# A change to a kernel

A Trainium2 kernel in raw Bass. Each change is traced through the code before it is run; then its result is given, and at the end why.

## The inputs

From the reference program:

~~~python
kernel_name = 'mk_cond_seq_d2_seqx_r2_331cf4'
~~~

The reference program's inputs, by name, type and shape:

~~~text
x: float32 [4, 1024, 512]
cond_1024: float32 [4, 512]
L0_cond_ln_g: float32 [512]
L0_cond_ln_b: float32 [512]
L0_cond_Wg: float32 [512, 512]
L0_cond_bg: float32 [512]
L0_cond_Wb: float32 [512, 512]
L0_cond_bb: float32 [512]
L0_cond_Wqkv: float32 [1536, 512]
L0_cond_bqkv: float32 [1536]
L0_cond_Wp: float32 [512, 512]
L0_cond_bp: float32 [512]
L0_cond_W1: float32 [2048, 512]
L0_cond_b1: float32 [2048]
L0_cond_W2: float32 [512, 2048]
L0_cond_b2: float32 [512]
L1_cond_g1: float32 [512]
L1_cond_w_ada1: float32 [1024, 512]
L1_cond_b_ada1: float32 [1024]
L1_cond_w_qkv: float32 [1536, 512]
L1_cond_b_qkv: float32 [1536]
L1_cond_w_proj: float32 [512, 512]
L1_cond_b_proj: float32 [512]
L1_cond_g2: float32 [512]
L1_cond_w_ada2: float32 [1024, 512]
L1_cond_b_ada2: float32 [1024]
L1_cond_w_fc1: float32 [2048, 512]
L1_cond_b_fc1: float32 [2048]
L1_cond_w_fc2: float32 [512, 2048]
L1_cond_b_fc2: float32 [512]
~~~

## The kernel

This version passes the check below. Parts that the changes do not touch are left out, as marked.

~~~python
from contextlib import ExitStack
from itertools import islice
import concourse.bass as bass
from concourse import mybir
FP32, BF16, F32R = mybir.dt.float32, mybir.dt.bfloat16, mybir.dt.float32r
ALU = mybir.AluOpType
ACT = mybir.ActivationFunctionType
AX = mybir.AxisListType
P = 128
B, T, D = 4, 1024, 512
H, HD = 16, 32
FF = 2048
TT = T // P
KC = D // P
FC = FF // P
HALF = 512
# ... lines 17 to 29 left out
W_AT = {name: i for i, (name, _, _) in enumerate(TERNARY)}
STREAMS = [("ada1", "ada2"), ("qkv", "proj"), ("fc1",), ("fc2",)]
SHAPES = {"ada1": (2, 2 * D), "ada2": (2, 2 * D), "qkv": (KC, D), "proj": (KC, D), "fc1": (KC, D), "fc2": (KC, D)}
PIECES = [[(W_AT[name], a, c, *SHAPES[name]) for name in names for _, k, n in [TERNARY[W_AT[name]]]
           for a in range(0, k, SHAPES[name][0]) for c in range(0, n, SHAPES[name][1])] for names in STREAMS]
PIECE = 4 * D
VECTORS = [("ln_g", KC), ("ln_b", KC), ("bg", KC), ("bb", KC), ("g1", KC), ("g2", KC), ("b_ada1", 2 * KC), ("b_ada2", 2 * KC)]
ROW = {name: sum(n for _, n in VECTORS[:i]) for i, (name, _) in enumerate(VECTORS)}
ROWS = sum(n for _, n in VECTORS)
class Chain:
    def __init__(self, eng, sem, start=0, total=None):
        self.eng, self.sem, self.start, self.total, self.n = eng, sem, start, total, 0
    def mark(self, ins):
        self.n += 1
        return ins.then_inc(self.sem, 1)
    def wait(self):
        self.eng.wait_ge(self.sem, self.start + self.n)
    def wait_alone(self):
        self.wait()
# ... lines 49 to 71 left out
def prepare(nc, ins, mods, wq, dws):
    Pending.mods, Pending.wq, Pending.dws = mods, wq, dws
    Pending.xq = nc.dram_tensor("xq1", [B, P, TT, D], BF16).ap()
# ... lines 75 to 77 left out
class Attention:
# ... lines 79 to 101 left out
    def __init__(self, nc, ctx, sems, name, scale, out_scale, ident, stage, staged, values, tok, ps, prior=None):
        sb = lambda n, s, d: ctx.enter_context(nc.sbuf_tensor(name + n, s, d))
        sem = lambda n: sems.new(name + n)
        self.nc, self.scale, self.out_scale, self.ident = nc, scale, out_scale, ident
# ... lines 106 to 139 left out
    def buffers(self, nc, sb):
# ... lines 141 to 146 left out
        self.ones = sb("unit", [P, HD], FP32)
# ... lines 148 to 155 left out
    def setup_pool(self, pool):
        ch = Chain(pool, self.s_set)
        def fill(ap, value):
            ch.mark(pool.memset(ap, value))
            ch.wait()
# ... lines 161 to 164 left out
        for u, sums in enumerate((3 * HD, 0)):
            for r in range(0, P, HD):
                if r != sums:
                    ch.mark(pool.affine_select(out=self.fold[:, u, 0:HD], in_=self.fold[:, u, 0:HD], compare_op=ALU.not_equal,
                                               fill=1.0, base=-r, pattern=[[-1, HD]], channel_multiplier=1))
                    ch.wait()
# ... lines 171 to 202 left out
    def first_loads(self, sp, b, some=range(3)):
        for j in some:
            self.load(sp, b, H * b + j, 0, j)
    def run_sp(self, sp, b, late, after, extra=None, ready=None):
        if ready:
            ready()
        def head(i, k, N, ok, steps):
            if ok(k + 3):
                self.load(sp, b, N + 3, i + (k + 3) // NJ, (k + 3) % NJ)
            elif ok(k + 2):
                for j in range(NJ):
                    sp.wait_ge(self.s_load[j], self.LD * NQ * (b + 1))
                late()
# ... lines 216 to 263 left out
    def m_transpose(self, pe, N, u):
        pe.wait_ge(self.s_mlo, N + 1)
        pe.transpose(self.mt_ps[u], self.mh[:, :].bitcast(FP32), self.ident).then_inc(self.s_mt, 1)
# ... lines 267 to 275 left out
    def values_round(self, pe, E, r):
# ... lines 277 to 281 left out
        used = [j for j, n in enumerate(self.SUM_USED) if n == r]
        pe.wait_ge(self.s_exp, CHUNKS * E + max(TT * half + kt for half, kt in self.VALUES[r] if kt != self.SUM) + 1 + self.EXP_CREDIT)
        pe.wait_ge(self.s_sum, 2 * self.PER_HALF * E + used[-1] + 1)
        for c, (half, kt) in enumerate(self.VALUES[r]):
# ... lines 286 to 289 left out
            mm = pe.matmul(self.ot[half % 2][HD * c:HD * (c + 1), :], weights, tile, start=r == rounds[0], stop=r == rounds[-1])
        mm.then_inc(self.s_pv, 1)
    def out_transpose(self, pe, U, u):
        pe.wait_ge(self.s_ots, U + 1 + 1)
        for t in range(4):
            for c in range(P // HD):
                mm = pe.matmul(self.ot[u][HD * c:HD * (c + 1), t * (HD + 1):(t + 1) * (HD + 1)],
                               self.ots[:, u, t * P + HD * c:t * P + HD * (c + 1)], self.fold[:, u, :], start=True, stop=True)
        mm.then_inc(self.s_otr, 1)
# ... lines 299 to 351 left out
    def warm(self, act, b):
        act.wait_ge(self.s_one, b)
        act.activation(self.one[:, :], self.ident[:, 0:1], ACT.Exp).then_inc(self.s_one, 1)
# ... lines 355 to 419 left out
def layer0(nc, ins, mod, x_in, x_out, ss1, ident, ps):
    ctx, sems = ExitStack(), Semaphores(nc)
    with ctx:
        sb = lambda n, s, d: ctx.enter_context(nc.sbuf_tensor("a_" + n, s, d))
        sem = lambda n: sems.new("a_" + n)
# ... lines 425 to 428 left out
        def kept(name, shape, other, wanted):
            at = -(-nc.sbuf_base // 32) * 32
            return keep.enter_context(nc.sbuf_tensor(name, shape, FP32)), nc.alloc_sbuf_tensor_at("a_" + other, wanted, F32R, offset=at)
# ... lines 432 to 435 left out
        stage = Pending.stage = [keep.enter_context(nc.sbuf_tensor(n, [P, KC, T], F32R)) for n in ("qh", "ql", "kh", "kl")]
        s_hi, s_lo = sem("hi"), sem("lo")
        att = Pending.att = Attention(nc, keep, sems, "a_", 1.0, float(D) ** -0.5, ident, stage, (s_hi, s_lo), xv, tok, ps)
# ... lines 439 to 444 left out
        mod_p = sb("mod_p", [P, 2 * B * KC], FP32)
        mod_e = sb("mod_e", [P, 4 * B * KC], FP32)
        mod_t = sb("mod_t", [4 * B * KC, P], FP32)
        cT = sb("cT", [P, KC, B], FP32)
        cqT = sb("cqT", [P, KC, B], BF16)
        cam = sb("cam", [B, 1 + B], FP32)
        cs = sb("cs", [P, 6, B], FP32)
        vT = sb("vT", [P, ROWS], FP32)
        emb = sb("emb", [P, 2, 2 * KC, B], FP32)
        unit = sb("all_one", [P, P], FP32)
        r1 = sb("r1", [P, 2, TT], FP32)
        am1 = sb("am1", [P, 5, TT], FP32)
        dq_t = mod_t[0:TT, :]
        part = sb("part", [P, len(PIECES), max(len(g) for g in PIECES)], FP32)
        inv = sb("inv", [P, len(TERNARY)], FP32)
        late = [t[:, :, :].bitcast(FP32).rearrange("p k t -> p (k t)") for t in stage]
        wp = late[0][:, 0:KC * D].rearrange("p (k n) -> p k n", k=KC)
        mod_r = late[0][:, KC * D:(KC + 2) * D].rearrange("p (i d) -> p i d", i=2)
        bp = late[0][:, (KC + 2) * D:(KC + 3) * D]
        oT = late[1].rearrange("p (k t) -> p k t", k=KC)
        h1 = late[2].rearrange("p (t d) -> p t d", t=TT)
        xn = late[3].rearrange("p (t d) -> p t d", t=TT)
# ... lines 467 to 472 stand in the diff
        rs = [sb(f"rs{i}", [P, TT], FP32) for i in range(2)]
        nm = sb("nm", [P, TT], FP32)
        st1 = sb("st1", [P, TT, 6], FP32)
        s_w, s_late = sem("w_in"), sem("late_in")
        s_x, s_res = sem("x_in"), sem("res_in")
        s_store = sem("store")
        s_vf, s_vt = sem("v_front"), sem("v_tail")
        s_var, s_sd = sem("var"), sem("sd_ok")
        s_z = sem("z")
        s_tr, s_trA, s_trF, s_trG, s_trD = sem("tr"), sem("trA"), sem("trF"), sem("trG"), sem("trD")
        s_nm = sem("nm")
        s_ghi, s_glo, s_ones = sem("w_hi"), sem("w_lo"), sem("ones")
        s_gin, s_gout = [sem(f"w_hi_in{g}") for g in range(5)], [sem(f"w_hi_out{g}") for g in range(5)]
        s_qk, s_next = sem("qk"), sem("next_in")
        s_vp, s_val = sem("vp"), sem("val")
# ... lines 488 to 494 stand in the diff
        s_emb, s_ve, s_mode, s_mte, s_rowse = (sem(n) for n in ("emb", "v_emb", "mod_e", "mod_e_t", "rows_e"))
        s_g1_in, s_sd2, s_v1, s_n1, s_n2 = (sem(n) for n in ("g1_in", "sd2", "v_next", "n1", "n2"))
        s_sc1, s_rnd1, s_q1, s_dq, s_qout = (sem(n) for n in ("sc1", "rnd1", "q1", "dq", "q1_out"))
        s_dqt, s_dqrow = sem("dq_t_ps"), sem("dq_row_ok")
        UN = 2 * KC
        mods, wq, dws = Pending.mods, Pending.wq, Pending.dws
        pflat = att.p[:, :, :].rearrange("p a n -> p (a n)")
        junk = att.ots[:, :, :].rearrange("p u n -> p (u n)").bitcast(BF16)
        piece = lambda b, j: pflat[:, PIECE * j:PIECE * (j + 1)] if b == 0 else pflat[:, 2 * PIECE + j % 2 * PIECE:2 * PIECE + (j % 2 + 1) * PIECE]
        done = lambda b: sum(len(g) for g in PIECES[:b])
        tensors = lambda b: sum(len(s) for s in STREAMS[:b])
        ORDER = lambda b: (0, 1, 2, 3) if b == 0 else (2, 3, 0, 1)
        def ternary(b, j):
# ... lines 508 to 513 left out
        bits = lambda b: [att.vx[1][:, :, :].rearrange("p t d -> p (t d)").bitcast(BF16)] + [buf(b)[:, t, 0:D // 2].bitcast(BF16) for t in range(TT - 1)]
        sums = nc.alloc_sbuf_tensor_at("a_w_hi", [P, 2 * T], F32R, offset=att.sum_at)
        HOMES = [att.q[3][:, :], att.k[3][:, :], sums[:, 0:T], sums[:, T:2 * T]]
        group = lambda g: HOMES[g].rearrange("p (k s c) -> p k s c", k=KC, s=2)
        value_hi = lambda i: HOMES[i].rearrange("p (k n) -> p k n", k=2)
        cut = lambda t, g: t[:, :, 0:2 * D].rearrange("p k (s q c) -> p k s q c", s=2, q=KC)[:, :, :, g, :]
        SD_AT, NORM_AT, LARGEST_AT, SCALE_AT, BITS_AT, DQT_AT, DQROW_AT = 2, 3, 7, 15, 16, 16, 18
        dq_ps = ps[0:TT, 7, P:2 * P]
        OUTS = 16 * (TT + 2)
        SUM_AT = ((4, 5, 6, 7), (None, None, 3, 4), (None, None, 3, 4), (None, None, 3, 4))
        ROUND_AT = ((10, 11, 12, 13),) + ((8, 9, 17, 18),) * 3
        TERN_AT = ((11, 12, 13, 14),) + ((10, 12, 19, 21),) * 3
        TOT_AT, INV_AT = (8, 6, 6, 6), (9, 6, 6, 6)
        EMB_AT, MODE_AT, MTE_AT, ROWSE_AT = 15, 16, 17, 18
        total = lambda i: ps[:, 7, 448 + i:449 + i]
# ... lines 529 to 536 stand in the diff
        table = lambda t, i: t.rearrange("p (b i k) -> p i k b", b=B, i=2)[:, i, :, :]
        mod_col = lambda b, i, k: mod_p[:, 2 * KC * b + KC * i + k:2 * KC * b + KC * i + k + 1]
        UNITS = [(m, c) for q in range(KC) for c in range(2) for m in (q, KC + q)]
        BANKS = (0, 1, 2, 6)
        bank = lambda v: BANKS[v % len(BANKS)]
        PRE = 8
        MT = 20
        HALVES = [(c, k) for c in range(2) for k in range(KC)]
        def batches(eng, front, batch):
            front(0)
            for b in range(B):
                batch(b, b == B - 1)
        with nc.Block() as block:
            @block.sync
            def _(sp):
                def front(b):
                    sp.dma_start(xn, x_in[bass.ds(b * T, T), :].rearrange("(t p) d -> p t d", p=P)).then_inc(s_x, 16)
                def weights(b, some):
                    for j in some:
                        i, a, c, k, n = PIECES[b][j]
                        sp.dma_start(piece(b, j).rearrange("p (k n) -> p k n", k=k),
                                     ins["w_" + TERNARY[i][0]][a * P:(a + k) * P, c:c + n].rearrange("(k p) n -> p k n", p=P)).then_inc(s_wl, 16)
                def store_hi(g):
                    for i in range(2) if g == KC else (g,):
                        sp.wait_ge(s_ghi, (KC if g == KC else 0) + i + 1)
                        sp.dma_start(Pending.w_hi[:, (KC if g == KC else 0) + i, :], HOMES[i].bitcast(FP32)).then_inc(s_gout[g], 16)
                def load_hi(g):
                    for i in range(2) if g == KC else (g,):
# ... lines 565 to 577 stand in the diff
                    weights(0, range(4))
                    sp.wait_ge(s_rows0, 1)
                    sp.dma_start(mod.rearrange("b i (k p) -> (b i k) p", p=P), mod_t[0:2 * B * KC, :]).then_inc(s_mout, 16)
                def quantized(b):
                    if b < B - 1:
                        sp.wait_ge(s_wout, 16 * (2 + done(b + 1) - done(1) + 2))
                        weights(b + 1, (0, 1))
                    for t in range(TT):
                        sp.wait_ge(s_q1, TT * b + t + 1)
                        sp.dma_start(Pending.xq[b, :, t, :], bits(b)[t]).then_inc(s_qout, 16)
                    sp.wait_ge(s_dq, b + 1)
                    sp.dma_start(Pending.dq_col[b, :, :], am1[:, 4, :]).then_inc(s_qout, 16)
                    sp.wait_ge(s_dqrow, b + 1)
                    sp.dma_start(Pending.dq_row[b, :].rearrange("(t p) -> t p", p=P), dq_t).then_inc(s_qout, 16)
                def batch(b, last):
                    def late():
                        if not last:
                            front(b + 1)
                        sp.wait_ge(s_mout, 16)
                        sp.dma_start(h1, x_in[bass.ds(b * T, T), :].rearrange("(t p) d -> p t d", p=P)).then_inc(s_res, 16)
                        sp.dma_start(wp, ins["wpT"].rearrange("(k p) n -> p k n", p=P)).then_inc(s_late, 16)
                        sp.dma_start(mod_r.rearrange("p i d -> p (i d)"),
                                     mod[bass.ds(b, 1), :, :].rearrange("a i d -> a (i d)").broadcast_to([P, 2 * D])).then_inc(s_late, 16)
                        sp.dma_start(bp, rows(ins["bp"], P)).then_inc(s_late, 16)
# ... lines 602 to 624 left out
                    att.run_sp(sp, b, late, after, ready=ready)
# ... lines 626 to 651 left out
            def _(pool):
                pool.memset(unit[:, :], 1.0).then_inc(s_unit, 1)
                pool.wait_ge(s_unit, 1)
# ... lines 655 to 660 left out
                def batch(b, last):
                    if b:
                        shift(b - 1)
                    for n, j in enumerate(ORDER(b)) if b else ():
# ... lines 665 to 668 left out
                    if b == 0:
                        pool.wait_ge(s_rowse, 1)
                        for i in range(2):
                            pool.dma_start(mods[i + 1].rearrange("b i (k p) -> (b i k) p", p=P),
                                           mod_t[2 * B * KC * i:2 * B * KC * (i + 1), :]).then_inc(s_wout, 16)
# ... lines 674 to 680 left out
                    pool.wait_ge(s_val, TT * (b + 1))
                    att.run_pool(pool, b)
                    pool.wait_ge(s_late, 48 * (b + 1))
                    for t in range(TT):
                        pool.wait_ge(s_zt, TT * b + t + 1)
                        pool.tensor_tensor(h1[:, t, :], h1[:, t, :], mod_r[:, 1, :], ALU.add).then_inc(s_hb, 1)
                    if last:
                        shift(b)
                batches(pool, lambda b: None, batch)
                pool.wait_ge(s_wout, 16 * (2 + done(B) - done(1)))
            @block.tensor
            def _(pe):
                def front(b, prior):
                    for n, (c, k) in enumerate(HALVES):
# ... lines 695 to 700 stand in the diff
                        for i in range(4):
                            mm = pe.transpose(ps[:, n, i * P:(i + 1) * P], xn[:, 4 * c + i, k * P:(k + 1) * P], ident)
                        mm.then_inc(s_tr, 1)
                def token_scales(b):
# ... lines 705 to 724 stand in the diff
                    att.credits_pe(pe)
                def batch(b, last):
                    def ready(g, i):
                        if b == 0:
                            pe.wait_ge((s_ghi, s_glo)[i], KC + 2 if g == KC else g + 1)
                        elif i == 0:
                            pe.wait_ge(s_gin[g], (32 if g == KC else 16) * b)
                    for v in range(2 * UN + TT):
                        g = min(v // 4, KC)
                        if v in (0, 2):
                            pe.wait_ge(s_trA, UN * b + KC * (v // 2 + 1))
                        if v == 0:
                            pe.wait_ge(s_trD, UN * b + 1)
# ... lines 738 to 744 left out
                        for i, (hw, hh) in enumerate(((True, True), (False, True), (True, False))):
# ... lines 746 to 749 left out
                            for k in range(KC):
# ... lines 751 to 758 left out
                                mm = pe.matmul(ps[:, bank(v), :], lhs, rhs, start=(i, k) == (0, 0), stop=(i, k) == (2, KC - 1))
                        mm.then_inc(s_qk if v < 2 * UN else s_vp, 1)
                        if 0 <= v - PRE < att.PRELUDE:
                            att.prelude_pe(pe, b, v - PRE)
                        if v == TOT_AT[b]:
                            for j, (i, _, _, _, _) in enumerate(PIECES[b]):
                                pe.wait_ge(s_wsum, done(b) + j + 1)
                                mm = pe.matmul(total(i), unit[:, :], part[:, b, j:j + 1], start=j == 0 or PIECES[b][j - 1][0] != i,
                                               stop=j + 1 == len(PIECES[b]) or PIECES[b][j + 1][0] != i)
                            mm.then_inc(s_tot, 1)
                        if b == 0 and v == EMB_AT:
                            pe.wait_ge(s_tern, len(PIECES[0]))
                            pe.wait_ge(s_inv, len(STREAMS[0]))
                            for i in range(2):
                                for c in range(2 * KC):
                                    for k in range(KC):
                                        mm = pe.matmul(emb_ps[:, i, c, :],
                                                       ternary(0, 2 * i + k // 2)[:, k % 2 * 2 * D + c * P:k % 2 * 2 * D + (c + 1) * P],
                                                       cqT[:, k, :], start=k == 0, stop=k == KC - 1)
                            mm.then_inc(s_emb, 1)
                        if b == 0 and v == MTE_AT:
                            pe.wait_ge(s_mode, 1)
                            pe.transpose(mode_ps, mod_e[:, :], ident).then_inc(s_mte, 1)
# ... lines 782 to 791 left out
                    for n, (c, k) in enumerate(HALVES):
                        for i in range(4):
                            mm = pe.transpose(ps[:, n, i * P:(i + 1) * P], tok[:, 4 * c + i, k * P:(k + 1) * P], ident)
                        mm.then_inc(s_op, 1)
# ... lines 796 to 798 left out
                    for t in range(TT):
                        for k in range(KC):
                            mm = pe.matmul(ps[:, t, :], oT[:, k, t * P:(t + 1) * P], wp[:, k, :],
                                           start=k == 0, stop=k == KC - 1)
                        mm.then_inc(s_y, 1)
                    if not last:
                        front(b + 1, b)
# ... lines 806 to 810 left out
            def _(act):
# ... lines 812 to 814 left out
                def modulate(b, some):
                    for n in some:
                        c, k = HALVES[n]
                        to = h_hi[:, k, c * HALF:(c + 1) * HALF]
                        if c:
                            act.wait_ge(s_trG, KC * b + k + 1)
                            act.activation(to, ps[:, n, :], ACT.Copy).then_inc(s_trA, 1)
                            continue
                        act.wait_ge(s_tr, UN * b + n + 1)
                        act.activation(to, ps[:, n, :], ACT.Identity,
                                       bias=mod_col(b, 1, k), scale=mod_col(b, 0, k)).then_inc(s_trA, 1)
                        act.activation(ps[:, n, :], ps[:, n, :], ACT.Identity,
                                       bias=mod_col(b, 1, k), scale=mod_col(b, 0, k)).then_inc(s_trF, 1)
                def split(g):
                    if g < KC:
                        act.activation(group(g), cut(w, g), ACT.Copy).then_inc(s_ghi, 1)
                        return
                    act.wait_ge(s_qk, 8)
                    for i in range(2):
                        act.wait_ge(s_gout[i], 16)
                        act.activation(value_hi(i), w[:, 2 * i:2 * i + 2, 2 * D:3 * D], ACT.Copy).then_inc(s_ghi, 1)
                def absolute(b, j):
                    act.wait_ge(s_wl, LOADS(b) + 16 * (4 if b == 0 else 2 if j < 2 else 4))
                    act.wait_ge(s_wsum, done(b) + j)
                    act.activation(junk, piece(b, j), ACT.Abs, accum_out=part[:, b, j:j + 1]).then_inc(s_wsum, 1)
                def square(b, t):
                    act.wait_ge(s_x1, TT * b + t + 1 + 1)
                    act.wait_ge(s_ss, TT * b + t + 1)
                    act.activation(att.ots[:, t % 2, :], xs[:, t, :], ACT.Square, accum_out=ss1[:, bass.ds(TT * b + t, 1)]).then_inc(s_ss, 1)
                def root(b):
                    act.wait_ge(s_ss, TT * (b + 1) + 1)
# ... lines 846 to 855 stand in the diff
                def batch(b, last):
                    def unit_work(v):
                        if v in SUM_AT[b]:
                            if b:
                                act.wait_ge(s_ss, TT * b + 1)
                            absolute(b, SUM_AT[b].index(v))
                        if v in ROUND_AT[b]:
                            n = ROUND_AT[b].index(v)
                            j = ORDER(b)[n]
                            i = PIECES[b][j][0]
                            act.wait_ge(s_inv, tensors(b + 1))
                            if b and n >= 2:
                                act.wait_ge(s_wl, LOADS(b) + 16 * 6)
                            act.activation(piece(b, j), piece(b, j), ACT.Identity, bias=MAGIC, scale=inv[:, i:i + 1]).then_inc(s_wr, 1)
# ... lines 870 to 873 left out
                    for v, (m, c) in enumerate(UNITS):
# ... lines 875 to 880 left out
                        if b == 0 and v % 4 == 1:
                            split(v // 4 + 1)
# ... lines 883 to 896 left out
                    for n, (c, k) in enumerate(HALVES):
# ... lines 898 to 902 left out
                    for t in range(TT + 1):
# ... lines 904 to 917 left out
                        if not last and t == 6:
                            modulate(b + 1, range(2))
                    if not last:
                        modulate(b + 1, range(2, UN))
# ... lines 922 to 934 left out
            def _(dve):
                FRONT, TAIL = TT + 1 + TT - 1 + 1, 3 * TT + TT + 2
                def stats(ch, t):
                    ch.mark(dve.bn_stats(st[:, t, :], xn[:, t, :]))
# ... lines 939 to 945 left out
                def normalize(ch, b):
# ... lines 947 to 949 left out
                    ch.wait()
                    for t in range(TT):
                        dve.tensor_scalar(xn[:, t, :], xn[:, t, :], mv[0][:, t, 0:1], rs[0][:, t:t + 1],
# ... lines 953 to 964 left out
                                      h_hi[:, k, c * HALF:(c + 1) * HALF].rearrange("p (t c) -> p t c", c=P),
                                      ALU.subtract).then_inc(s_trD, 1)
                def modulate(b, half):
                    for k in range(KC):
                        if half == 0:
                            exact(b, k)
                        rest(b, KC * half + k)
                def split(g):
                    if g < KC:
                        dve.wait_ge(s_ghi, g + 1)
                        dve.tensor_tensor(cut(w_lo, g), cut(w, g), group(g), ALU.subtract).then_inc(s_glo, 1)
                        return
                    for i in range(2):
# ... lines 978 to 992 stand in the diff
                    ch.wait()
                    ch.mark(dve.tensor_scalar(cs[:, 2, :], cs[:, 1, :], 127.0, None, ALU.mult))
                    ch.wait()
                    ch.mark(dve.tensor_tensor(emb[:, 0, 0:KC, :], cT[:, :, :], along(2, KC), ALU.mult))
                    ch.wait()
                    ch.mark(dve.tensor_scalar(emb[:, 0, KC:2 * KC, :], emb[:, 0, 0:KC, :], MAGIC, None, ALU.add))
# ... lines 999 to 1005 stand in the diff
                    ch.wait()
                    ch.mark(dve.tensor_tensor(table(mod_p[:, :], 0), gam, across("ln_g"), ALU.mult))
# ... lines 1008 to 1015 stand in the diff
                    ch.mark(dve.reciprocal(r1[:, 1, :], r1[:, 0, :]))
                    ch.wait()
                    dve.wait_ge(s_g1_in, 16 * (b + 1))
                def modulated(b, t):
                    dve.scalar_tensor_tensor(buf(b)[:, t, :], xs[:, t, :], r1[:, 1, t:t + 1], g1[:, 0, :], ALU.mult, ALU.mult).then_inc(s_n1, 1)
                def largest(ch, b, t):
                    dve.wait_ge(s_n2, TT * b + t + 1)
                    ch.mark(dve.tensor_reduce(am1[:, 0, t:t + 1], buf(b)[:, t, :], AX.X, ALU.max, apply_absolute_value=True))
                def scales(ch, b):
                    ch.wait()
                    if b:
                        dve.wait_ge(s_qout, OUTS * b)
                    ch.mark(dve.tensor_scalar(am1[:, 1, :], am1[:, 0, :], Q_EPS, None, ALU.max))
                    ch.wait()
                    ch.mark(dve.reciprocal(am1[:, 2, :], am1[:, 1, :]))
                    dve.tensor_scalar(am1[:, 4, :], am1[:, 1, :], dws[:, W_AT["qkv"]:W_AT["qkv"] + 1], 1.0 / 127.0, ALU.mult, ALU.mult).then_inc(s_dq, 1)
                    ch.wait()
# ... lines 1033 to 1044 left out
                def embeddings():
# ... lines 1046 to 1049 left out
                    ch.wait()
                    for i in range(2):
                        ch.mark(dve.tensor_tensor(emb[:, i, :, :], emb_ps[:, i, :, :], along(4 + i, 2 * KC), ALU.mult))
                    ch.wait()
                    for i in range(2):
                        ch.mark(dve.tensor_tensor(emb[:, i, 0:KC, :], emb[:, i, 0:KC, :], across(f"b_ada{i + 1}"), ALU.add))
                    ch.wait()
                    for i in range(2):
                        t = mod_e[:, 2 * B * KC * i:2 * B * KC * (i + 1)]
                        ch.mark(dve.scalar_tensor_tensor(table(t, 0), emb[:, i, 0:KC, :], 1.0, across(f"g{i + 1}"), ALU.add, ALU.mult))
                        ch.mark(dve.tensor_tensor(table(t, 1), emb[:, i, KC:2 * KC, :], across(f"b_ada{i + 1}", KC, KC), ALU.add))
                    ch.wait()
                    dve.sem_inc(s_mode, 1)
                def first(b):
# ... lines 1064 to 1081 stand in the diff
                            m, c = UNITS[v]
                            dve.wait_ge(s_hi, 2 * UN * b + v + 1)
                            hi, lo = stage[0:2] if m < KC else stage[2:4]
                            cols = slice(c * HALF, (c + 1) * HALF)
                            dve.scalar_tensor_tensor(lo[:, m % KC, cols], ps[:, bank(v), :], bqk[:, m:m + 1],
                                                     hi[:, m % KC, cols], ALU.add, ALU.subtract).then_inc(s_lo, 1)
                        else:
                            t = v - 2 * UN
                            dve.wait_ge(s_vp, TT * b + t + 1)
                            dve.tensor_tensor(xv[:, t, :], ps[:, bank(v), :], bv[:, :], ALU.add).then_inc(s_val, 1)
                        if 0 <= v - PRE < att.PRELUDE:
                            att.prelude_dve(dve, b, v - PRE)
                        if b == 0 and v % 4 == 2 and v < 2 * UN:
                            split(v // 4 + 1)
                        if v == INV_AT[b]:
                            dve.wait_ge(s_tot, b + 1)
                            for name in STREAMS[b]:
# ... lines 1099 to 1101 left out
                                chw.wait()
# ... lines 1103 to 1134 left out
                        if b == 0 and v == ROWSE_AT:
                            dve.wait_ge(s_mte, 1)
                            dve.wait_ge(s_mout, 16)
                            dve.tensor_copy(mod_t[:, :], mode_ps).then_inc(s_rowse, 1)
                    ch = Chain(dve, s_vf, FRONT * (b + 1), FRONT)
                    def spare(i):
                        if i == 0:
                            dve.wait_ge(s_res, 16 * (b + 1))
                            dve.wait_ge(s_late, 48 * (b + 1))
                            if not last:
                                dve.wait_ge(s_x, 16 * (b + 2))
# ... lines 1146 to 1152 left out
                    for n, (c, k) in enumerate(HALVES):
# ... lines 1154 to 1159 left out
                    for t in range(TT + 2):
# ... lines 1161 to 1164 left out
                        if 1 <= t <= TT:
                            dve.wait_ge(s_sd1, TT * b + t)
                            cht.mark(dve.reciprocal(rs[1][:, t - 1:t], sd[1][:, t - 1:t]))
                            cht.wait()
                            dve.tensor_scalar(nm[:, t - 1:t], mv[1][:, t - 1, 0:1], rs[1][:, t - 1:t], -1.0, ALU.mult, ALU.mult).then_inc(s_nm, 1)
                        if t >= TT and not last:
                            modulate(b + 1, t - TT)
# ... lines 1172 to 1199 left out
def layer1a(nc, ins, mod, wq, dws, x_in, x_out, ss1, ss2, ident, identb, ps):
    ctx, sems = ExitStack(), Semaphores(nc)
    with ctx:
        sb = lambda n, s, d: ctx.enter_context(nc.sbuf_tensor("b_" + n, s, d))
        sem = lambda n: sems.new("b_" + n)
        xv, tok, stage, w, wp = Pending.xv, Pending.tok, Pending.stage, Pending.w, Pending.wp
        s_hi, s_lo = sem("hi"), sem("lo")
        att = Attention(nc, ctx, sems, "b_", float(HD) ** -0.5, 1.0, ident, stage, (s_hi, s_lo), xv, tok, ps, Pending.att)
# ... lines 1208 to 1216 left out
        late = [t[:, :, :].bitcast(FP32).rearrange("p k t -> p (k t)") for t in stage]
        xq = late[2][:, 0:2 * T].bitcast(BF16).rearrange("p (t d) -> p t d", t=TT)
        xq = [xq[:, t, :] for t in range(TT)]
        bp = late[2][:, 3 * T:3 * T + D]
        s_w, s_late, s_bv = sem("bqk_in"), sem("late_in"), sem("bv_in")
        s_x, s_dqr, s_store = sem("x_in"), sem("dqr_in"), sem("store")
# ... lines 1223 to 1242 left out
        bv = late[2][:, 3 * T + D:3 * T + 2 * D]
        tokq = [att.vx[1][:, :, :].rearrange("p t d -> p (t d)").bitcast(BF16)] + [halves[:, t, 0, :] for t in range(TT - 1)]
        xres = att.p[:, 4:8, :].rearrange("p a (h n) -> p (a h) n", h=2)
        def qf(v):
            if v < EARLY:
                return late[v % 4 // 2][:, 3 * T + v % 2 * HALF:3 * T + (v % 2 + 1) * HALF]
# ... lines 1249 to 1260 left out
        def products(nxt, tail):
# ... lines 1262 to 1274 left out
            return [(kind, n, banks[i % len(banks)], order[i - len(banks)] if i >= len(banks) else None,
                     chunks.index((kind, n)) if (kind, n) in chunks else None) for i, (kind, n) in enumerate(order)]
# ... lines 1277 to 1287 left out
        with nc.Block() as block:
            @block.sync
            def _(sp):
                def front(b):
                    if b:
                        sp.dma_start(late[2][:, 0:2 * T].bitcast(BF16), Pending.xq[bass.ds(b, 1), :, :, :].rearrange("a p t d -> p (a t d)")).then_inc(s_x, 16)
                    sp.dma_start(dqr[:, :], Pending.dq_row[bass.ds(b, 1), :].broadcast_to([P, T])).then_inc(s_dqr, 16)
                    sp.dma_start(dqc[:, :], Pending.dq_col[bass.ds(b, 1), :, :].rearrange("a p t -> p (a t)")).then_inc(s_dqr, 16)
                def attend(b, last):
                    def late_load():
                        sp.dma_start(bp, rows(ins["b_proj"], P)).then_inc(s_late, 16)
                        if not last:
                            sp.dma_start(bv, rows(ins["b_v"], P)).then_inc(s_bv, 16)
                    def after():
                        if last:
                            sp.wait_ge(KINDS["V"][1], TT * B)
                            sp.wait_ge(s_store, 16 * TT + 16)
                            for dst, src in ((next_x[:, 0:TT, :], x_out[0:T, :].rearrange("(t p) d -> p t d", p=P)),
                                             (next_mod[:, 0, :, :].rearrange("p i d -> p (i d)"),
                                              rows(Pending.mods[2][0, :, :].rearrange("i d -> (i d)"), P)),
                                             (next_w1[:, :, :], wq["fc1"]), (next_b1[:, :], rows(ins["b_fc1"], P)),
                                             (next_b2[:, :], rows(ins["b_fc2"], P))):
                                sp.dma_start(dst, src).then_inc(s_next, 16)
                    def extra(n):
                        if n == 5 and not last:
                            for j in range(NJ):
                                sp.wait_ge(att.s_load[j], att.LD * (NQ * b + 2))
                            front(b + 1)
# ... lines 1316 to 1319 left out
                    for i, part in enumerate(s_res):
                        t = 2 * i
                        sp.dma_start(xres[:, t:t + 2, :], x_in[bass.ds(b * T + t * P, 2 * P), :].rearrange("(t p) d -> p t d", p=P)).then_inc(part, 16)
# ... lines 1323 to 1336 left out
                front(0)
                sp.dma_start(bqk[:, :], ins["b_qk"]).then_inc(s_w, 16)
                sp.dma_start(bv, rows(ins["b_v"], P)).then_inc(s_bv, 16)
# ... lines 1340 to 1344 left out
            def _(pool):
# ... lines 1346 to 1348 left out
                def work(order, nxt, tail):
# ... lines 1350 to 1354 left out
                    def rest(v):
                        pool.wait_ge(s_whole, (UN - EARLY) * nxt + v - EARLY + 1)
                        hi, lo = parts(v)
                        pool.tensor_tensor(lo, qf(v), hi.bitcast(FP32), ALU.subtract).then_inc(s_lo, 1)
# ... lines 1359 to 1376 left out
                pool.wait_ge(s_w, 16)
                rounds(pool, attend, work)
            @block.tensor
            def _(pe):
                att.credits_pe(pe)
                def product(kind, n, out, nxt, tail):
                    if kind in "XT":
                        src = tokq if kind == "T" else xq if nxt else first_xq
                        if kind == "X" and n == 0 and nxt:
                            pe.wait_ge(s_x, 16 * nxt)
                        for t in range(TT):
                            if kind == "T" and n == 0:
                                pe.wait_ge(s_q, TT * tail + t + 1)
                            mm = pe.transpose(out.bitcast(BF16)[:, t * P:(t + 1) * P], src[t][:, n * P:(n + 1) * P], identb)
                    else:
                        if n == 0:
                            pe.wait_ge(KINDS["T" if kind == "Y" else "X"][2], KC * ((tail if kind == "Y" else nxt) + 1))
                        for k in range(KC):
# ... lines 1395 to 1401 left out
                            mm = pe.matmul(out, lhs, rhs, start=k == 0, stop=k == KC - 1)
                    mm.then_inc(KINDS[kind][1], 1)
# ... lines 1404 to 1438 left out
            def _(act):
# ... lines 1440 to 1459 left out
                def high(n, nxt, tail):
                    m, c = UNITS[n]
                    if n == 0:
                        act.wait_ge(s_w, 16)
# ... lines 1464 to 1472 left out
                def work(order, nxt, tail):
                    if nxt is None:
                        act.wait_ge(att.s_one, 1)
                        act.activation(att.one[:, :], ident[:, 0:1], ACT.Sqrt).then_inc(att.s_one, 1)
                    for i, (kind, n, bank, before, part) in enumerate(order):
# ... lines 1478 to 1508 left out
            def _(dve):
                SCT = 2 * TT + 1 + 3
                def scales(ch):
                    ch.wait()
                    ch.mark(dve.tensor_scalar(am[:, 1, :], am[:, 0, :], Q_EPS, None, ALU.max))
                    ch.wait()
                    ch.mark(dve.reciprocal(am[:, 2, :], am[:, 1, :]))
                    ch.mark(dve.tensor_scalar(am[:, 4, :], am[:, 1, :], dws[:, W_AT["proj"]:W_AT["proj"] + 1], 1.0 / 127.0, ALU.mult, ALU.mult))
                    ch.wait()
# ... lines 1518 to 1540 left out
                def low(v, nxt):
                    dve.wait_ge(s_hi, UN * nxt + v + 1)
                    hi, lo = parts(v)
                    dve.scalar_tensor_tensor(lo, qf(v), bqk[:, UNITS[v][0]:UNITS[v][0] + 1], hi,
# ... lines 1545 to 1563 left out
                def work(order, nxt, tail):
                    if tail is not None:
# ... lines 1566 to 1569 left out
                        cht.wait()
# ... lines 1571 to 1589 left out
                dve.wait_ge(s_w, 16)
# ... lines 1591 to 1593 left out
def layer1b(nc, ins, mod, wq, dws, x_in, out, ss2, identb, ps):
# ... lines 1595 to 1599 left out
    with ctx:
        sb = lambda n, s, d: ctx.enter_context(nc.sbuf_tensor("c_" + n, s, d))
        sem = lambda n: sems.new("c_" + n)
# ... lines 1603 to 1623 left out
        s_x = [sem(f"xin{b}") for b in range(B)]
# ... lines 1625 to 1628 left out
        s_xn, s_xm, s_xs, s_xb = sem("xn"), sem("xm"), sem("xs"), sem("xb_ok")
# ... lines 1630 to 1646 left out
        with nc.Block() as block:
            @block.sync
            def _(sp):
                for b in range(1, B):
                    sp.dma_start(x[:, TT * b:TT * (b + 1), :], x_in[b * T:(b + 1) * T, :].rearrange("(t p) d -> p t d", p=P)).then_inc(s_x[b], 16)
# ... lines 1652 to 1662 left out
            def _(pool):
# ... lines 1664 to 1666 left out
                def modulate(n, r):
                    pool.wait_ge(s_xn, n + 1)
                    pool.tensor_tensor(tk[:, r % 2, :], tk[:, r % 2, :], mt(n, 0), ALU.mult).then_inc(s_xm, 1)
# ... lines 1670 to 1674 left out
                steps(pool, ((6, modulate), (6, shift), (6, bias)), all_mod)
            @block.tensor
            def _(pe):
                def x_transpose(n, r):
                    pe.wait_ge(s_q[0], n + 1)
                    pe.wait_ge(s_xtc, n + 1)
                    for k in range(KC):
                        mm = pe.transpose(xt_ps[:, k * P:(k + 1) * P], xq[:, r % 2, k * P:(k + 1) * P], identb)
                    mm.then_inc(s_xt, 1)
                def fc1(n, r):
                    pe.wait_ge(s_xtc, n + 1 + 1)
                    for j in range(4):
                        if j % 2 == 0:
                            pe.wait_ge(s_h, 2 * n + j // 2 + 1)
                        for k in range(KC):
                            mm = pe.matmul(f1[:, j, :], xqT[:, r % 2, k, :], w1[:, k, j * HALF:(j + 1) * HALF],
                                           start=k == 0, stop=k == KC - 1)
                        mm.then_inc(s_f1, 1)
                def h_transpose(n, r):
                    pe.wait_ge(s_q[1], n + 1)
                    for k in range(FC):
                        if k % 8 == 0:
                            pe.wait_ge(s_hc, 2 * n + k // 8 + 1)
                        mm = pe.transpose(ht_ps[k // 8][:, k % 8 * P:(k % 8 + 1) * P], hq[:, r % 2, k * P:(k + 1) * P], identb)
                        if k % 8 == 7:
                            mm.then_inc(s_ht, 1)
                def fc2(c):
                    def stage(n, r):
# ... lines 1703 to 1705 left out
                        for k in range(8 * c, 8 * c + 8):
                            mm = pe.matmul(f2, hT[:, r % 2, k, :], w2[:, k, :], start=k == 0, stop=k == FC - 1)
                        if c:
                            mm.then_inc(s_f2, 1)
# ... lines 1710 to 1712 left out
            def _(act):
# ... lines 1714 to 1719 left out
                def all_x():
                    for b in range(1, B):
                        act.wait_ge(s_x[b], 16)
# ... lines 1723 to 1746 left out
            def _(dve):
# ... lines 1748 to 1751 left out
                for i, name in enumerate(("fc1", "fc2")):
# ... lines 1753 to 1807 left out
def build(nc, ins, x_in, x_out):
    ctx = ExitStack()
    with ctx:
# ... lines 1811 to 1814 left out
        ident = ctx.enter_context(nc.sbuf_tensor("ident", [P, P], FP32))
        identb = ctx.enter_context(nc.sbuf_tensor("identb", [P, P], BF16))
# ... lines 1817 to 1820 left out
        with nc.Block() as block:
            @block.gpsimd
            def _(pool):
                identity(pool, ident[:, :], s_id)
            @block.vector
            def _(dve):
                dve.wait_ge(s_id, 2)
                dve.tensor_copy(identb[:, :], ident[:, :]).then_inc(s_id, 1)
                dve.wait_ge(s_id, 3)
        prepare(nc, ins, mods, wq, dws)
        ps = ctx.enter_context(nc.psum_tensor("ps", [P, 8, HALF], FP32))
        layer0(nc, ins, mods[0], x_in, x1, ss1[:, :], ident[:, :], ps)
        layer1a(nc, ins, mods[1], wq, dws, x1, x2, ss1[:, :], ss2[:, :], ident[:, :], identb[:, :], ps)
        layer1b(nc, ins, mods[2], wq, dws, x2, x_out, ss2[:, :], identb[:, :], ps)
def kernel(**inputs):
# ... lines 1836 to 1843 left out
    arrays = {
        "x": a["x"].reshape(B * T, D), "c": a["cond_1024"], "cT": a["cond_1024"].T,
        "wqkvT": w0, "bqk": b0[:2 * D].reshape(2 * KC, P).T, "bv": b0[2 * D:],
        "wpT": a[l0 + "Wp"].T, "bp": a[l0 + "bp"], "wgT": a[l0 + "Wg"].T, "wbT": a[l0 + "Wb"].T,
# ... lines 1848 to 1854 left out
    ins = {n: nc.dram_tensor("in_" + n, v.shape, mybir.dt.from_np(v.dtype), kind="ExternalInput").ap()
           for n, v in arrays.items()}
    out = nc.dram_tensor("out", (B * T, D), FP32, kind="ExternalOutput").ap()
    build(nc, ins, ins["x"], out)
    r = run_bass_kernel_spmd(nc, [{"in_" + n: v for n, v in arrays.items()}], core_ids=[0])
    return r.results[0]["out"].reshape(B, T, D)
~~~

## The check

Each version is built for the chip and then run in the instruction-level simulator with its race detector on. The run must end, and the outputs must be finite and agree with the reference within bounds. A version can fail by a data race, a semaphore race, a deadlock, NaN or inf, wrong values, a read of memory that it has not written, or a refusal by the build. The simulator fills memory that was never written with NaN and refuses most reads of bytes that still belong to an earlier tile.

## Change 1, to the kernel above

~~~diff
--- before.py
+++ after.py
@@ -467,6 +467,7 @@
         wgb = late[0].rearrange("p (i k n) -> p i k n", i=2, k=KC)
         c4 = late[1][0:B, 0:D]
         vrow = late[1][0:ROWS, D:D + P]
+        gb_rows = late[1][0:B, 2 * D:4 * D].rearrange("b (i d) -> b i d", i=2)
         st = sb("st", [P, TT, 6], FP32)
         mv = [sb(f"mv{i}", [P, TT, 2], FP32) for i in range(2)]
         sd = [sb(f"sd{i}", [P, TT], FP32) for i in range(2)]
@@ -488,7 +489,8 @@
         s_op, s_opA, s_opD = sem("op"), sem("opA"), sem("opD")
         s_y, s_xb, s_h1 = sem("y"), sem("xb"), sem("h1")
         s_var1, s_sd1, s_zt, s_hb, s_x1, s_ss = (sem(n) for n in ("var1", "sd1_ok", "zt", "hb", "x1", "ss_ok"))
-        s_small, s_wgb, s_unit, s_cd, s_cb, s_vt_ps = (sem(n) for n in ("small", "wgb_in", "unit_ok", "cd", "cb", "vec_t"))
+        s_x0, s_ct, s_gbc, s_gbt = (sem(n) for n in ("x_in_half", "cT_in", "gb_rows", "gb_t"))
+        s_small, s_wg, s_wb, s_unit, s_cd, s_cb, s_vt_ps = (sem(n) for n in ("small", "wg_in", "wb_in", "unit_ok", "cd", "cb", "vec_t"))
         s_gb, s_mod0, s_mt0, s_rows0, s_pro = (sem(n) for n in ("gb", "mod0", "mod0_t", "rows0", "v_pro"))
         s_mout, s_wl, s_wsum, s_tot, s_inv, s_wr = (sem(n) for n in ("mout", "wl", "wsum", "tot", "inv_ok", "wr"))
         s_vw, s_clip, s_tern, s_wout = (sem(n) for n in ("v_weights", "clip", "tern", "wout"))
@@ -529,8 +531,9 @@
         emb_ps = ps[:, 7, 0:4 * B * KC].rearrange("p (i c b) -> p i c b", i=2, b=B)
         mode_ps = ps[0:4 * B * KC, 7, P:2 * P]
         vec_ps = ps[:, 4, 0:ROWS]
-        gb_ps = ps[:, 6, 0:2 * KC * B].rearrange("p (i c b) -> p i c b", i=2, b=B)
-        cam_ps = ps[:, 5, 0:B]
+        gb_row_ps = ps[0:B, 5:7, :]
+        gb_ps = ps[:, 4, P:P + 2 * KC * B].rearrange("p (i c b) -> p i c b", i=2, b=B)
+        cam_ps = ps[:, 7, P:P + B]
         mod0_ps = ps[0:2 * B * KC, 7, 0:P]
         across = lambda name, n=KC, at=0: vT[:, ROW[name] + at:ROW[name] + at + n].rearrange("p (c a) -> p c a", a=1).broadcast_to([P, n, B])
         along = lambda i, n: cs[:, i, :].rearrange("p (a b) -> p a b", a=1).broadcast_to([P, n, B])
@@ -565,13 +568,14 @@
                         sp.wait_ge(s_gout[g], 32 if g == KC else 16)
                         sp.dma_start(HOMES[i].bitcast(FP32), Pending.w_hi[:, (KC if g == KC else 0) + i, :]).then_inc(s_gin[g], 16)
                 def first(b):
+                    for lo, landed in ((0, s_x0), (4, s_x)):
+                        sp.dma_start(xn[:, lo:lo + 4, :], x_in[lo * P:(lo + 4) * P, :].rearrange("(t p) d -> p t d", p=P)).then_inc(landed, 16)
+                    sp.dma_start(cT[:, :, :], ins["cT"].rearrange("(k p) b -> p k b", p=P)).then_inc(s_ct, 16)
+                    for i, (n, landed) in enumerate((("wgT", s_wg), ("wbT", s_wb))):
+                        sp.dma_start(wgb[:, i, :, :], ins[n].rearrange("(k p) n -> p k n", p=P)).then_inc(landed, 16)
                     sp.dma_start(c4, ins["c"]).then_inc(s_small, 16)
-                    sp.dma_start(cT[:, :, :], ins["cT"].rearrange("(k p) b -> p k b", p=P)).then_inc(s_small, 16)
                     for name, n in VECTORS:
                         sp.dma_start(vrow[ROW[name]:ROW[name] + n, :], ins[name].rearrange("(k p) -> k p", p=P)).then_inc(s_small, 16)
-                    for i, n in enumerate(("wgT", "wbT")):
-                        sp.dma_start(wgb[:, i, :, :], ins[n].rearrange("(k p) n -> p k n", p=P)).then_inc(s_wgb, 16)
-                    front(0)
                     for dst, src in ((w[:, :, :], ins["wqkvT"].rearrange("(k p) n -> p k n", p=P)),
                                      (bqk[:, :], ins["bqk"]), (bv[:, :], rows(ins["bv"], P))):
                         sp.dma_start(dst, src).then_inc(s_w, 16)
@@ -695,6 +699,12 @@
                         if k == 0:
                             pe.wait_ge(s_z, TT * b + 4 * (c + 1))
                         if b == 0 and n == 4:
+                            pe.wait_ge(s_mod0, 1)
+                            pe.transpose(mod0_ps, mod_p[:, :], ident).then_inc(s_mt0, 1)
+                            pe.wait_ge(s_unit, 1)
+                            pe.wait_ge(s_cd, 1)
+                            pe.matmul(cam_ps, unit[0:B, :], cam[:, 1:1 + B], start=True, stop=True).then_inc(s_cb, 1)
+                        if b == 0 and n == 7:
                             pe.wait_ge(s_rows0, 1)
                         if prior is not None:
                             pe.wait_ge(s_h1, TT * prior + n + 1)
@@ -705,20 +715,19 @@
                     pe.wait_ge(s_dq, b + 1)
                     pe.transpose(dq_ps, am1[:, 4, :], ident).then_inc(s_dqt, 1)
                 def first(b):
-                    pe.wait_ge(s_small, 16 * (2 + len(VECTORS)))
+                    pe.wait_ge(s_ct, 16)
+                    for i, landed in enumerate((s_wg, s_wb)):
+                        pe.wait_ge(landed, 16)
+                        for k in range(KC):
+                            mm = pe.matmul(gb_row_ps[:, i, :], cT[:, k, :], wgb[:, i, k, :], start=k == 0, stop=k == KC - 1)
+                        mm.then_inc(s_gb, 1)
+                    pe.wait_ge(s_small, 16 * (1 + len(VECTORS)))
                     pe.transpose(vec_ps, vrow, ident[0:ROWS, 0:ROWS]).then_inc(s_vt_ps, 1)
-                    pe.wait_ge(s_unit, 1)
-                    pe.wait_ge(s_cd, 1)
-                    pe.matmul(cam_ps, unit[0:B, :], cam[:, 1:1 + B], start=True, stop=True).then_inc(s_cb, 1)
-                    pe.wait_ge(s_wgb, 32)
                     for i in range(2):
+                        pe.wait_ge(s_gbc, i + 1)
                         for c in range(KC):
-                            for k in range(KC):
-                                mm = pe.matmul(gb_ps[:, i, c, :], wgb[:, i, k, c * P:(c + 1) * P], cT[:, k, :],
-                                               start=k == 0, stop=k == KC - 1)
-                    mm.then_inc(s_gb, 1)
-                    pe.wait_ge(s_mod0, 1)
-                    pe.transpose(mod0_ps, mod_p[:, :], ident).then_inc(s_mt0, 1)
+                            mm = pe.transpose(gb_ps[:, i, c, :], gb_rows[:, i, c * P:(c + 1) * P], ident[0:B, 0:B])
+                    mm.then_inc(s_gbt, 1)
                     front(0, None)
                     pe.wait_ge(s_w, 16 * 3)
                     pe.wait_ge(att.s_set, att.SET)
@@ -846,10 +855,10 @@
                     act.activation(r1[:, 0, :], ss1[:, TT * b:TT * (b + 1)], ACT.Sqrt, bias=RMS_EPS, scale=1.0 / D).then_inc(s_sd2, 1)
                 def first(b):
                     roots(0)
+                    act.wait_ge(s_w, 16 * 3)
+                    split(0)
                     act.wait_ge(s_mod0, 1)
                     modulate(0, range(UN))
-                    act.wait_ge(s_w, 16 * 3)
-                    split(0)
                     att.credits_act(act)
                 def rounded(b, t):
                     act.activation(buf(b)[:, t, :], buf(b)[:, t, :], ACT.Identity, bias=MAGIC, scale=am1[:, 3, t:t + 1]).then_inc(s_rnd1, 1)
@@ -978,15 +987,23 @@
                         dve.wait_ge(s_ghi, KC + i + 1)
                         dve.tensor_tensor(w_lo[:, 2 * i:2 * i + 2, 2 * D:3 * D], w[:, 2 * i:2 * i + 2, 2 * D:3 * D], value_hi(i),
                                           ALU.subtract).then_inc(s_glo, 1)
-                def conditions(ch):
-                    dve.wait_ge(s_small, 16 * (2 + len(VECTORS)))
+                def vectors(ch):
+                    for i in range(2):
+                        dve.wait_ge(s_gb, i + 1)
+                        dve.tensor_copy(gb_rows[:, i, :], gb_row_ps[:, i, :]).then_inc(s_gbc, 1)
+                    dve.wait_ge(s_small, 16 * (1 + len(VECTORS)))
                     ch.mark(dve.tensor_reduce(cam[:, 0:1], c4, AX.X, ALU.max, apply_absolute_value=True))
                     ch.wait()
                     dve.tensor_scalar(cam[:, 1:1 + B], ident[0:B, 0:B], cam[:, 0:1], None, ALU.mult).then_inc(s_cd, 1)
                     dve.wait_ge(s_vt_ps, 1)
                     ch.mark(dve.tensor_copy(vT[:, :], vec_ps))
+                def rows0():
+                    dve.wait_ge(s_mt0, 1)
+                    dve.tensor_copy(mod_t[0:2 * B * KC, :], mod0_ps).then_inc(s_rows0, 1)
+                def conditions(ch):
                     dve.wait_ge(s_cb, 1)
                     ch.mark(dve.tensor_scalar(cs[:, 0, :], cam_ps, Q_EPS, None, ALU.max))
+                    rows0()
                     ch.wait()
                     ch.mark(dve.reciprocal(cs[:, 1, :], cs[:, 0, :]))
                     ch.mark(dve.tensor_scalar(cs[:, 3, :], cs[:, 0, :], 1.0 / 127.0, None, ALU.mult))
@@ -999,7 +1016,8 @@
                     ch.wait()
                     ch.mark(dve.tensor_scalar(cqT[:, :, :], emb[:, 0, KC:2 * KC, :], MAGIC, None, ALU.subtract))
                 def style(ch):
-                    dve.wait_ge(s_gb, 1)
+                    ch.wait()
+                    dve.wait_ge(s_gbt, 1)
                     gam, bet = emb[:, 1, 0:KC, :], emb[:, 1, KC:2 * KC, :]
                     ch.mark(dve.tensor_tensor(gam, gb_ps[:, 0, :, :], across("bg"), ALU.add))
                     ch.mark(dve.tensor_tensor(bet, gb_ps[:, 1, :, :], across("bb"), ALU.add))
@@ -1008,8 +1026,6 @@
                     ch.mark(dve.tensor_tensor(gam, gam, across("ln_b"), ALU.mult))
                     ch.wait()
                     dve.tensor_tensor(table(mod_p[:, :], 1), bet, gam, ALU.add).then_inc(s_mod0, 1)
-                    dve.wait_ge(s_mt0, 1)
-                    dve.tensor_copy(mod_t[0:2 * B * KC, :], mod0_ps).then_inc(s_rows0, 1)
                 NEXT = 1 + TT + 2
                 def inverse_roots(ch, b):
                     dve.wait_ge(s_sd2, b + 1)
@@ -1064,18 +1080,21 @@
                     att.credits_dve(dve)
                     dve.sem_inc(s_x1, 1)
                     chp = Chain(dve, s_pro)
-                    conditions(chp)
-                    dve.wait_ge(s_x, 16)
                     ch = Chain(dve, s_vf, 0, FRONT)
+                    dve.wait_ge(s_x0, 16)
                     for t in range(TT):
+                        if t == 4:
+                            dve.wait_ge(s_x, 16)
                         stats(ch, t)
                     aggregate(ch)
                     normalize(ch, 0)
+                    vectors(chp)
                     style(chp)
-                    modulate(0, 0)
-                    modulate(0, 1)
                     dve.wait_ge(s_w, 16 * 3)
                     split(0)
+                    modulate(0, 0)
+                    conditions(chp)
+                    modulate(0, 1)
                 def batch(b, last):
                     for v in range(2 * UN + TT):
                         if v < 2 * UN:
~~~

### Trace

1. The diff, hunk by hunk.
 - `gb_rows` is a new view of `late[1][0:B, 2*D:4*D]`, SBUF, partitions 0-3, columns 1024-2047.
 - New semaphores `s_x0, s_ct, s_gbc, s_gbt`; `s_wgb` becomes `s_wg`, `s_wb`.
 - `gb_row_ps = ps[0:B, 5:7, :]` (banks 5, 6); `gb_ps` moves to bank 4, columns 128-159; `cam_ps` moves to bank 7, columns 128-131.
 - SP `first`: x arrives in two halves, then cT, wg, wb, c4 and the vectors; `front(0)` is removed.
 - PE `front`: the mod0 transpose and the cam matmul go in before n == 4; the `s_rows0` wait moves to n == 7.
 - PE `first`: row matmuls, `vec_ps` transpose, row transposes.
 - ACT `first`: `split(0)` comes ahead of `modulate`.
 - DVE: `vectors`, `rows0`, `conditions`, `style` and `first` are reordered.

2. SP counts. `s_small` receives c4 (16) plus eight vectors (128), which is 144. PE and DVE wait 16*(1+8) = 144. `s_ct` gets 16 and PE waits 16. `s_wg` and `s_wb` get 16 each, waited at 16. `s_x` gets 16 from the second half; later, `s_x` is waited at 16*(b+2) = 32 for b = 0, met by `front(1)`. The count of `s_x` does not move.

3. Does `gb_rows` overlap another user of `late[1]`? c4 is columns 0-511 on partitions 0-3; vrow is 512-639 on 48 rows (4*6 + 2*8 = 40 rows in fact). gb_rows is 1024-2047. `late[1]` is KC*T = 4096 columns. They are disjoint. wgb is `late[0]`, 2*4*512 = 4096 columns, which fits. stage[1] is the `lo` of q, first written by DVE at batch 0 after `s_hi`; ACT writes `hi` in stage[0] after `s_qk`. PE read wgb and gb_rows before its first product, so ACT's write to stage[0] comes after PE completions through `s_qk`. DVE writes stage[1] after `s_hi`, which follows `s_qk`. Closed.

4. Row matmul shape: lhsT `cT[:, k, :]` is [128, 4], rhs `wgb[:, i, k, :]` is [128, 512], output `ps[0:4, 5+i, :]` is [4, 512]: one bank of 512 fp32. K is 128, dtype FP32 on both. This gives c @ W, M = 4. Flags start k == 0, stop k == 3. Value: row b, column n. The transpose of `[4, 128]` with `ident[0:4, 0:4]` gives [128, 4], written to `gb_ps[:, i, c, :]`, the same meaning as the old `wgb.T @ cT`. cT's semaphore is waited.

5. Does DVE reading bank 5 collide with PE writing bank 6? Different banks. After i = 0, PE writes bank 6 and DVE copies bank 5 under `s_gb >= 1`. DVE copies bank 6 under `s_gb >= 2`. PE then writes bank 4 with vec_ps: no other user yet. Good.

6. Bank 4 is next. PE writes vec_ps columns 0-39, incrementing `s_vt_ps`. Then PE waits `s_gbc >= 1` and writes gb_ps (bank 4, columns 128 on). DVE reads vec_ps after `s_vt_ps >= 1`. Can the two run at once? DVE's order in `vectors`: both copies mark `s_gbc` (1, 2), then the wait for `s_small`, tensor_reduce, `ch.wait()`, tensor_scalar, wait `s_vt_ps`, `tensor_copy(vT, vec_ps)`. PE's order: `s_small`, transpose vec, wait `s_gbc` 1, four transposes into bank 4, wait `s_gbc` 2, four more with `s_gbt` on the last.

7. The question is whether anything orders DVE's vec_ps read against PE's gb_ps transposes. DVE waits only `s_vt_ps >= 1`, which rises before the gb transposes. PE waits only `s_gbc >= 2`, which rises before DVE reads. The gb transposes and the `tensor_copy` out of bank 4 touch one bank on all four quadrants, with disjoint columns. The Trainium skill's PSUM page says a TensorE write and a VectorE read on one bank × quadrant collide even at disjoint columns, and that the guard must be by bank. No semaphore lies between them in either direction.

8. Timing of that pair: after `s_small` reaches 144, PE does one transpose and then, with `s_gbc` already 2, eight short transposes. DVE meanwhile does a reduce over [4, 512], a wait on itself, a tensor_scalar, and then the copy. The reduce is 512 elements at 0.96 GHz, over 500 ns; eight fp32 transposes with 4 moving rows may be done first. In time they may not coincide. Whether the detector judges by ordering or by overlap in time is then what decides it. A check that "nothing orders" would report it regardless of timing.

9. Did the earlier version hold similar unordered bank pairs? Before: vec_ps bank 4, cam_ps bank 5, gb_ps bank 6, mod0_ps bank 7: a bank each. In the old one DVE copied vec_ps while PE went on to banks 5 and 6. PE's `front` wrote bank 4 at n = 4 only after `s_rows0`, so every bank was guarded. The new layout puts two in bank 4 without such a guard.

10. Bank 7 likewise: PE writes mod0_ps (columns 0-127, partitions 0-31 since 2*B*KC = 32) with `s_mt0`, then cam_ps (columns 128-131, all partitions) with `s_cb`. DVE's `conditions` waits `s_cb >= 1`, after both PE writes, and reads cam_ps; then `rows0` reads mod0_ps. PE waits `s_rows0 >= 1` before writing bank 7 at n = 7. The cam read precedes rows0 on DVE but cam's completion is `ch.mark`; DVE finishes in its queue order. Ordered on bank 7.

11. Banks 4-6 in `front`: n = 4 writes bank 4 after `s_mod0`, which follows style's reads of gb_ps; the vT copy is closed by `style`'s `ch.wait()`. n = 5, 6 write banks 5, 6 after `s_gbc` 2 (waited). n = 0-3 use banks 0-3. Closed.

12. Deadlock trial. DVE normalize needs `s_sd` from ACT `roots(0)`, which comes first. PE `first` does not need z until `front`. DVE `vectors` needs `s_gb`, `s_vt_ps`: PE supplies both before waiting on more than `s_gbc`. `s_mod0` follows `s_gbt`. ACT `split(0)` needs only `s_w`; DVE `split(0)` needs `s_ghi`. DVE `modulate(0, 0)` needs PE n = 0..3 and ACT, available after `s_mod0`. `conditions` needs `s_cb`, which needs `s_unit`, `s_cd`, given. `modulate(0, 1)` needs n = 4..7, and n = 7 needs `s_rows0` from `conditions`, ahead of it. No cycle.

13. Chain marks on `s_pro`: cam reduce, vT copy, two style adds, and so on, each counted by chp.n in issue order; totals are not fixed. `emb[:, 0]` is written by conditions and `emb[:, 1]` by style: disjoint. `conditions` reads `cs` from its own chain. mod_t is read by SP after `s_rows0`. Fine.

14. Weighing. All else closes. The remaining fault is bank 4: the PE transposes into `gb_ps` and the DVE read of `vec_ps`, neither ordered. It exists on every schedule as a missing order, and is met before any value is compared. The forecast is a PSUM bank conflict, reported as a data race, with some doubt left for a detector that goes by bytes or by overlap in time.

Verdict before the run: it fails with a data race (chance of passing: 40 in 100).

### Result

The version failed with a data race.

~~~text
PsumBankConflict: PSUM bank conflict (core 0): DVE READ(ps) and the earlier PE WRITE(ps) both use PSUM bank 4, partitions 0-31, and nothing orders them: the earlier instruction is PE instruction #17 and engine DVE is only synchronized with PE instructions through #9.
Prior Instruction I-3366 :  PE Matmult out=[dt.float32@ps_set+2204:[[4096, 128], [1, 4]]] in=[dt.float32@ident_set:[[128, 4], [1, 4]], dt.float32@ql_set+1920:[[4096, 4], [1, 128]]] start_tensor_calc=True stop_tensor_calc=True is_transpose=True tile_size=(32, 128) tile_position=(0, 0)  update:S[a_gb_t]++1
Current Instruction I-18474 : DVE TensorCopy wait:S[a_vec_t]>=1 out=[dt.float32@a_vT_set:[[40, 128], [1, 40]]] in=[dt.float32@ps_set+2048:[[4096, 128], [1, 40]]]  update:S[a_v_pro]++1
~~~

## Trying a fix

Steps 6 to 9 found this pair: DVE's read of `vec_ps` against #17, the last `gb_ps` transpose (2204 = 2048 + 128 + 28). DVE is synchronized only through #9, the `vec_ps` transpose. Bank 7 separates them; its next write waits `s_mod0`. Step 12 likely missed `exact` needing n = 7, so `conditions` moves ahead.

~~~diff
--- before.py
+++ after.py
@@ -531,5 +531,5 @@
         emb_ps = ps[:, 7, 0:4 * B * KC].rearrange("p (i c b) -> p i c b", i=2, b=B)
         mode_ps = ps[0:4 * B * KC, 7, P:2 * P]
-        vec_ps = ps[:, 4, 0:ROWS]
+        vec_ps = ps[:, 7, 0:ROWS]
         gb_row_ps = ps[0:B, 5:7, :]
         gb_ps = ps[:, 4, P:P + 2 * KC * B].rearrange("p (i c b) -> p i c b", i=2, b=B)
@@ -1093,6 +1093,6 @@
                     dve.wait_ge(s_w, 16 * 3)
                     split(0)
+                    conditions(chp)
                     modulate(0, 0)
-                    conditions(chp)
                     modulate(0, 1)
                 def batch(b, last):
~~~

Bank 4 then holds only `gb_ps` until n = 4. Bank 7 is rewritten after `s_mod0`, which follows `style`'s first wait and so the `vT` copy. With `conditions` first, `s_cb` comes from n = 4 and `s_rows0` frees n = 7 before `modulate(0, 0)` can need it. No count or space changes. The remaining risk is a buffer overlap in left-out lines, exposed by the earlier `split(0)`; a pass is likely. Chance of passing: 84 in 100.

The patched version passed the check.

The pass bears out the `vec_ps` move; the patched version was not run on a chip. The patch cures the bank 4 fault with no new wait. The `conditions` hunk was not run alone, so the deadlock it guards against, a guess at the left-out lines of `exact`, is unproven. It gives up the change's order: all the `cs` and `cqT` arithmetic of `conditions` now precedes `modulate(0, 0)`, where moving the `cam_ps` read and `rows0()` might do.

## Why change 1 failed

The deciding rule is on the Trainium skill's PSUM page: two engines on one bank and quadrant collide even at disjoint columns, so the guard goes by bank. Before the change `vec_ps`, `cam_ps`, `gb_ps` and `mod0_ps` had a bank each, and PE's next write to bank 4, at n = 4, waited for `s_rows0`. On a chip an overlap would raise an error and could return wrong data; whether the two overlap in time there is not known.

The trace in hindsight. The forecast was right. Step 7 decided it: neither `s_vt_ps` nor `s_gbc` orders the pair. Step 3 says "on 48 rows", which its own bracket corrects to 40. The result settles the doubt in steps 8 and 14: for two different engines in PSUM, the checker goes by ordering and by bank and quadrant, not by bytes or timing. Step 12's finding of no cycle leaned on left-out lines of `exact` and `rest`. The printed lines speak against it without proving it: DVE's `modulate(0, 0)` calls `exact(b, k)` for every k, and ACT waits for `s_trG` before it copies each of the banks n = 4 to 7. The failing run stopped at the race, and the patched version moved `conditions`, so neither run tests it.

To carry over. When a change moves a PSUM view into a bank that another view occupies, check that accesses to that bank by two different engines are ordered wherever they share a 32-partition quadrant, even at disjoint columns. A semaphore on the first write does not cover later writes to that bank.
